# A change to a kernel

A Trainium2 kernel in raw Bass. Each change is traced through the code before it is run; then its result is given, and at the end why.

## The inputs

The reference program's inputs, by name, type and shape:

~~~text
x: float32 [4, 256, 128]
ctx_1024: float32 [4, 512, 128]
mask_1xSxS2_bk1: bool [1, 256, 512]
L0_xattn_Wq: float32 [128, 1024]
L0_xattn_bq: float32 [1024]
L0_xattn_Wk: float32 [128, 1024]
L0_xattn_bk: float32 [1024]
L0_xattn_Wv: float32 [128, 1024]
L0_xattn_bv: float32 [1024]
L0_xattn_Wo: float32 [1024, 128]
L0_xattn_bo: float32 [128]
L0_ffn_w_gate: float32 [128, 8]
L0_ffn_b_gate: float32 [8]
L0_ffn_W1: float32 [8, 128, 512]
L0_ffn_b1: float32 [8, 512]
L0_ffn_W2: float32 [8, 512, 128]
L0_ffn_b2: float32 [8, 128]
~~~

## The kernel

This version passes the check below. Parts that the changes do not touch are left out, as marked.

~~~python
from contextlib import ExitStack
import concourse.bass as bass
from concourse import mybir
from concourse.alu_op_type import AluOpType as ALU
ACT = mybir.ActivationFunctionType
AX = mybir.AxisListType
F32 = mybir.dt.float32
BF16 = mybir.dt.bfloat16
I32 = mybir.dt.int32
U8 = mybir.dt.uint8
P = 128
BANK = 512
TAIL = 64
MASKED = -1e30
HUGE = 3e38
EPS = 1e-5
def xattn_moe(nc, x, ctx_in, mask, Wq, bq, Wk, bk, Wv, bv, Wo, bo,
              w_gate, b_gate, W1, b1, W2, b2, out):
    B, S, D = x.shape
    SK = ctx_in.shape[1]
    HD = Wq.shape[1]
    DH = 64
    H = HD // DH
    E = w_gate.shape[1]
    F = W1.shape[2]
    QT = S // P
    NT = B * QT
    N = NT * P
    FT = HD // P
    HC = F // P
    SCALE = DH ** -0.5
# ... lines 32 to 37 stand in the diff
    with ExitStack() as stack:
        def sb(name, shape, dt=F32):
            return stack.enter_context(nc.sbuf_tensor(name, shape, dt))
        def sem(name):
            return stack.enter_context(nc.semaphore(name))
        banks = [stack.enter_context(nc.psum_tensor(f"bank{i}", [P, BANK], F32)) for i in range(8)]
        score_bank = [[banks[0], banks[1]], [banks[2], banks[3]]]
        turn_bank = [banks[4], banks[5]]
# ... lines 46 to 52 stand in the diff
        ctx_all = sb("ctx_all", [P, SK // P, D])
        wq_sb = sb("wq_sb", [P, HD])
        wk_sb = sb("wk_sb", [P, HD])
        wv_sb = sb("wv_sb", [P, HD])
# ... lines 57 to 61 left out
        bg_wide = sb("bg_wide", [P, 1, E])
# ... lines 63 to 65 left out
        ident = sb("ident", [P, P])
        ident_bf = sb("ident_bf", [P, P], BF16)
        ones = sb("ones", [P, P])
        ones_bf = sb("ones_bf", [P, P], BF16)
        before = sb("before", [P, P], BF16)
        minus_half = sb("minus_half", [P, NT])
        falling = sb("falling", [P, QT, E])
# ... lines 73 to 77 left out
        stats = sb("stats", [P, NT, nc.vector.BN_STATS_DIM])
        mean_var = sb("mean_var", [P, NT, nc.vector.BN_AGGR_DIM])
        var_eps = sb("var_eps", [P, NT])
        rstd = sb("rstd", [P, NT])
        normed = sb("normed", [P, NT, D])
# ... lines 83 to 92 left out
        ctx_T = sb("ctx_T", [P, BANK])
# ... lines 94 to 98 left out
        VO_BLOCKS = H * SK // P
        vo = sb("vo", [P, VO_BLOCKS, D])
# ... lines 101 to 105 left out
        stats2 = sb("stats2", [P, QT, nc.vector.BN_STATS_DIM])
        mean_var2 = sb("mean_var2", [P, QT, nc.vector.BN_AGGR_DIM])
        var_eps2 = sb("var_eps2", [P, QT])
        rstd2 = sb("rstd2", [P, QT])
        token_rows = sb("token_rows", [P, NT, ROW])
        normed2 = sb("normed2", [P, QT, D])
        normed2_T = sb("normed2_T", [P, S])
        logits = sb("logits", [P, QT, E])
        below_max = sb("below_max", [P, QT, E])
        exps = sb("exps", [P, QT, E])
        gate_neg_max = sb("gate_neg_max", [P, QT])
        gate_sum = sb("gate_sum", [P, QT])
        candidates = sb("candidates", [P, QT, E])
        chosen = sb("chosen", [P, QT])
        onehot = sb("onehot", [P, QT, E], BF16)
        seen = sb("seen", [P, E], BF16)
        ranks = sb("ranks", [P, QT, E])
        rank = sb("rank", [P, QT])
        row_of = sb("row_of", [P, NT], I32)
# ... lines 125 to 142 left out
        results = flat[:, TILES * (ROW + P + D):TILES * (ROW + P + 2 * D)].rearrange("p (t d) -> p t d", d=D)
        w1_stage = zero_padded[:, 0:3 * F].rearrange("p (i f) -> p i f", i=3)
        hidden = zero_padded[:, 3 * F:5 * F].rearrange("p (i f) -> p i f", i=2)
        b1_stage = sb("b1_stage", [P, 3, HC])
# ... lines 147 to 165 stand in the diff
        slot_ready, turned, turn_drained = sem("slot_ready"), sem("turned"), sem("turn_drained")
        staged, hid_filled, relu_done = sem("staged"), sem("hid_filled"), sem("relu_done")
        y_filled, plus_ready, result_ready, result_scattered = map(sem, ("y_filled", "plus_ready", "result_ready", "result_scattered"))
        tokens_ready = sem("tokens_ready")
        def semaphores(name):
            return {signal: sem(f"{name}_{signal}") for signal in (
                "ctx_loaded", "mask_ready", "filled", "drained", "odd_drained", "scored", "max_ready",
# ... lines 173 to 180 left out
        def steps(W):
            rotation = [work_bank, turn_bank[0], turn_bank[1]]
            turn = 0
            def rotating(stages):
                nonlocal turn
                for stage in stages:
                    yield "work", stage, rotation[turn % 3]
                    turn += 1
            keys = [("k", m) for m in range(0, FT, 1 if W == SK else 2)]
# ... lines 190 to 215 stand in the diff
                        if g == 0 and j == 1 and b >= 1:
                            yield "normalise", b - 1
                        if room:
                            yield "work", room.pop(0), work_bank
# ... lines 220 to 222 left out
                        if g == 0 and j == 1 and b >= 1:
                            yield "h_T", b - 1
                        if g == 0 and j == 0 and b >= 2:
                            yield "rank", b - 2
                        if room:
# ... lines 228 to 237 stand in the diff
                    yield "turn", held, 0
# ... lines 239 to 248 stand in the diff
                count += kind == "work"
                if kind == "work" and at == stage:
                    return count
# ... lines 252 to 258 stand in the diff
                             ctx_in.rearrange("(c r) k d -> r k c d", r=2)[r, SK - TAIL:SK, :, :]).then_inc(tail_loaded, 16)
            sp.dma_start(wk_sb[:], Wk).then_inc(wk_loaded, 16)
            sp.dma_start(wv_sb[:], Wv).then_inc(wv_loaded, 16)
            sp.dma_start(wo_sb[:], Wo.rearrange("(m p) d -> p m d", p=P)).then_inc(wo_loaded, 16)
            sp.dma_start(wg_sb[:], w_gate).then_inc(router_loaded, 16)
            sp.dma_start(bg_wide[:], b_gate.partition_broadcast(P).unsqueeze(1)).then_inc(router_loaded, 16)
            sp.wait_ge(more_consts, 2)
            sp.dma_start(regions[0:SPARE * P, :].rearrange("(t p) d -> p t d", p=P),
                         empty_row[:].to_broadcast([P, SPARE, ROW])).then_inc(regions_cleared, 16)
            sp.dma_start(regions[N:(E + 1) * N, :].rearrange("(t p) d -> p t d", p=P),
                         empty_row[:].to_broadcast([P, E * NT, ROW])).then_inc(regions_cleared, 16)
            sp.dma_start(w1_sb[:], W1.rearrange("e d f -> d e f")).then_inc(experts_loaded, 16)
            sp.dma_start(w2_sb[:].rearrange("p e (c d) -> p e c d", d=D),
                         W2.rearrange("e (c p) d -> p e c d", p=P)).then_inc(experts_loaded, 16)
            sp.dma_start(b2_wide[:], b2.partition_broadcast(P)).then_inc(experts_loaded, 16)
            sp.wait_ge(flag_ready, 1)
            flag = sp.value_load(short_flag[0:1, 0:1], min_val=0, max_val=1)
            with sp.If(flag == 0):
                for b in range(B):
                    if b:
                        sp.wait_ge(full["drained"], work_until(SK, ("ctx", b - 1)))
                    sp.dma_start(ctx_all[:], ctx_in[b].rearrange("(t p) d -> p t d", p=P)).then_inc(full["ctx_loaded"], 16)
            sp.wait_ge(table_ready, 1)
            sp.wait_ge(scattered, 16 * NT)
            for i in range(TILES):
                row = sp.value_load(first_row[0:1, i:i + 1], min_val=0, max_val=(E + 1) * N - P)
                sp.dma_start(tile_rows[:, i, :], regions[bass.ds(row, P), :]).then_inc(tile_loaded[i], 16)
        @block.gpsimd
        def _(pool):
            pool.memset(ident[:], 0.0).then_inc(cleared, 1)
            pool.memset(ones[:], 1.0).then_inc(consts_made, 1)
            pool.memset(minus_half[:], -0.5).then_inc(consts_made, 1)
            pool.wait_ge(cleared, 1)
# ... lines 292 to 302 stand in the diff
            pool.memset(empty_row[:, :, INDEX], float(N)).then_inc(more_consts, 1)
            pool.iota(falling[:], [[0, QT], [-1, E]], base=E, channel_multiplier=0,
                      allow_small_or_imprecise_dtypes=True).then_inc(more_consts, 1)
# ... lines 306 to 313 left out
            pool.memset(seen[:], 0.0).then_inc(more_consts, 1)
            pool.wait_ge(more_consts, 1)
            pool.affine_select(out=before[:], in_=ones_bf[:], compare_op=ALU.is_gt, fill=0.0, base=0,
# ... lines 317 to 334 stand in the diff
                HB = heads_a_bank(W)
                for j in range(QT):
                    hidden_keys = mask_u8[:, j, SK - W:SK].unsqueeze(1).to_broadcast([P, HB, W])
                    last = pool.tensor_scalar(mask_bias[:, j, :].rearrange("p (h w) -> p h w", w=W),
                                              hidden_keys, MASKED, None, ALU.mult)
                last.then_inc(signals["mask_ready"], 1)
                for kind, at, *rest in steps(W):
                    if kind == "inverse":
                        n, r = number(W, *at), rest[0]
                        pool.wait_ge(signals["inv_ready"], 2 * n + r + 1)
                        p = probs[:, n % 2, r, :].rearrange("p (h w) -> p h w", w=W)
                        inv = inv_sum[:, n % 2, r, 0:HB].unsqueeze(2).to_broadcast([P, HB, W])
                        pool.tensor_tensor(p, p, inv, ALU.mult).then_inc(signals["normalised"], 1)
# ... lines 348 to 351 left out
            pool.wait_ge(flag_ready, 1)
            flag = pool.value_load(short_flag[0:1, 0:1], min_val=0, max_val=1)
            with pool.If(flag == 1):
# ... lines 355 to 362 stand in the diff
                pool.wait_ge(tokens_ready, i + 1)
                pool.wait_ge(result_ready, i + 1)
                pool.indirect_dma_start(out=out_rows, out_offset=bass.IndirectOffsetOnAxis(ap=token_of[:, i:i + 1], axis=0),
# ... lines 366 to 382 left out
        def _(act):
            act.dma_start(bias_rows[0:FT, :], bq.rearrange("(m p) -> m p", p=P)).then_inc(biases_loaded, 16)
            act.dma_start(bias_rows[FT:2 * FT, :], bk.rearrange("(m p) -> m p", p=P)).then_inc(biases_loaded, 16)
            act.dma_start(bias_rows[2 * FT:3 * FT, :], bv.rearrange("(m p) -> m p", p=P)).then_inc(biases_loaded, 16)
            act.dma_start(bias_rows[3 * FT:NB, :], b1.rearrange("e (c p) -> (e c) p", p=P)).then_inc(biases_loaded, 16)
            act.dma_start(wq_sb[:], Wq).then_inc(wq_loaded, 16)
            act.dma_start(bo_wide[:], bo.partition_broadcast(P).unsqueeze(1)).then_inc(bo_loaded, 16)
# ... lines 390 to 398 stand in the diff
            def attention(W, signals):
                HB = heads_a_bank(W)
                width = SK if W == SK else B * W
                def exponentials(n, r):
                    act.wait_ge(signals["max_ready"], 2 * n + r + 1)
                    if n >= 2:
                        act.wait_ge(signals["turn_filled"], 2 * (n - 2) + r + 1)
# ... lines 406 to 410 left out
                    last.then_inc(signals["exp_done"], 1)
                def odd_heads(stage, bank, count):
                    act.wait_ge(signals["filled"], count)
# ... lines 414 to 422 left out
                    last.then_inc(signals["odd_drained"], 1)
                count = 0
# ... lines 425 to 433 left out
            act.wait_ge(flag_ready, 1)
            flag = act.value_load(short_flag[0:1, 0:1], min_val=0, max_val=1)
            with act.If(flag == 1):
# ... lines 437 to 443 stand in the diff
            def relu(i):
                act.wait_ge(hid_filled, i + 1)
                if i >= 2:
# ... lines 447 to 463 left out
        def _(pe):
            def queries(bank, b, m0):
                for m in range(m0, m0 + 2):
# ... lines 467 to 473 stand in the diff
                pe.wait_ge(normed_ready, i + 1)
# ... lines 475 to 514 stand in the diff
                count = turns = odd = 0
                free_when = {}
                count_at = {}
                def claim(bank, *reads):
                    for signal, value in free_when.get(id(bank), ()):
                        pe.wait_ge(signal, value)
                    free_when[id(bank)] = reads
                def work(stage, bank):
                    nonlocal count, odd
                    count += 1
                    count_at[stage] = count
                    kv = stage[0] in ("k", "v")
# ... lines 527 to 545 stand in the diff
                                             ctx_T[:, 0:width], start=True, stop=True)
                    elif stage[0] == "q":
                        last = queries(bank, *stage[1:])
                    else:
                        _, b, c = stage
                        if c == 0:
                            pe.wait_ge(signals["drained"], max(n for s, n in count_at.items() if s[0] == "v"))
                            pe.wait_ge(signals["odd_drained"], odd)
                            if b == 0:
                                pe.wait_ge(wo_loaded, 16)
                        for k in range(4):
                            blk = c * 4 + k
                            if W == SK:
                                h, t = blk // (SK // P), blk % (SK // P)
                                m, values = h // 2, kv_full[:, h // 2, h % 2, t * P:(t + 1) * P]
                            else:
                                m, values = blk, v_short[:, blk, b, :, :].rearrange("p r k -> p (r k)")
                            last = pe.matmul(bank[:, k * D:(k + 1) * D], values, wo_sb[:, m, :], start=True, stop=True)
                    last.then_inc(signals["filled"], 1)
                def score(b, j, g):
                    n = number(W, b, j, g)
                    if n == 0:
                        pe.wait_ge(consts_made, 4)
# ... lines 569 to 575 stand in the diff
                        bank = score_bank[n % 2][r]
                        if n >= 2:
                            pe.wait_ge(signals["exp_done"], 2 * (n - 2) + r + 1)
# ... lines 579 to 589 left out
                        last.then_inc(signals["scored"], 1)
# ... lines 591 to 599 left out
                def output(b, j, g):
                    if g == 0:
                        if b or j:
                            pe.wait_ge(x1_ready, b * QT + j)
                        if j == 0:
                            pe.wait_ge(signals["drained"], count_at["vo", b, 2 * groups(W) - 1])
                    base = 0 if W == SK else (b % 2) * 8
                    for r in range(2):
                        pe.wait_ge(signals["turn_drained"], turns - 1 + r)
# ... lines 609 to 613 left out
                    last.then_inc(signals["out_filled"], 1)
                for kind, at, *rest in steps(W):
                    if kind == "work":
                        work(at, rest[0])
                    elif kind == "score":
                        score(*at)
                    elif kind == "turn":
                        turn(*at, rest[0])
# ... lines 622 to 634 stand in the diff
            with pe.If(flag == 1):
# ... lines 636 to 649 stand in the diff
                pe.wait_ge(slot_ready, i + 1)
                pe.transpose(banks[4 + i % 2][:, 0:P], slot_normed[:, i, :], ident[:]).then_inc(turned, 1)
            def hidden_tile(i):
# ... lines 653 to 691 left out
        def _(dve):
            def chained(signal):
                links = 0
                def after(instruction):
                    nonlocal links
                    links += 1
                    instruction.then_inc(signal, 1)
                    dve.wait_ge(signal, links)
                return after
# ... lines 701 to 726 stand in the diff
                bias = bq_scaled[:, m:m + 2].unsqueeze(2).to_broadcast([P, 2, S])
# ... lines 728 to 789 stand in the diff
                count = 0
                after = chained(signals["dve_done"])
                def work(stage, bank):
                    nonlocal count
                    count += 1
                    dve.wait_ge(signals["filled"], count)
# ... lines 796 to 802 stand in the diff
                        bias = bias_T[0:DH, col:col + many].unsqueeze(2).to_broadcast([DH, many, width])
                        if W == SK:
                            to = kv_full[0:DH, stage[1]:stage[1] + 1, 0, :]
# ... lines 806 to 815 left out
                    elif stage[0] == "q":
                        last = drain_queries(bank, *stage[1:])
                    else:
                        _, b, c = stage
# ... lines 820 to 823 left out
                for kind, at, *rest in steps(W):
# ... lines 825 to 837 left out
                    elif kind == "turn":
                        turns += 1
                        dve.wait_ge(signals["turn_filled"], turns)
                        dve.tensor_copy(probs_T[:, rest[0], :], turn_bank[rest[0]][:]).then_inc(signals["turn_drained"], 1)
                    elif kind == "inverse":
                        n, r = number(W, *at), rest[0]
                        dve.wait_ge(signals["exp_done"], 2 * n + r + 1)
                        dve.reciprocal(inv_sum[:, n % 2, r, 0:HB], row_sum[:, n % 2, r, 0:HB]).then_inc(signals["inv_ready"], 1)
                    elif kind == "out":
                        b, j, g = at
                        if g == groups(W) - 1:
                            if b == 0 and j == 0:
                                dve.wait_ge(x_bo_ready, 1)
                            dve.wait_ge(signals["out_filled"], number(W, *at) + 1)
                            dve.scalar_tensor_tensor(out=token_rows[:, b * QT + j, 0:D], in0=out_bank[:, 0:D],
# ... lines 853 to 861 stand in the diff
                        drain_normed(at)
                    elif kind == "logits":
                        choose(at, after)
                    elif kind == "rank":
                        place(at, after)
            dve.wait_ge(flag_ready, 1)
            flag = dve.value_load(short_flag[0:1, 0:1], min_val=0, max_val=1)
            with dve.If(flag == 1):
# ... lines 870 to 883 stand in the diff
            after(dve.tensor_tensor(pairs[:], tiles_of[:].unsqueeze(1).to_broadcast([1, E, E]), upto[:], ALU.mult))
            after(dve.tensor_reduce(end_of[:], pairs[:], AX.X, ALU.add))
            after(dve.tensor_tensor(passed[:], tile_index[:], end_of[:].unsqueeze(1).to_broadcast([1, TILES, E]), ALU.is_ge))
# ... lines 887 to 892 left out
            dve.scalar_tensor_tensor(out=first_row[:], in0=first_f[:], scalar=-float(P), in1=row_f[:], op0=ALU.mult,
                                     op1=ALU.add).then_inc(table_ready, 1)
# ... lines 895 to 959 left out
~~~

## The check

Each version is built for the chip and then run in the instruction-level simulator with its race detector on. The run must end, and the outputs must be finite and agree with the reference within bounds. A version can fail by a data race, a semaphore race, a deadlock, NaN or inf, wrong values, a read of memory that it has not written, or a refusal by the build. The simulator fills memory that was never written with NaN and refuses most reads of bytes that still belong to an earlier tile. The race detector takes semaphore waits and drains, with what follows from them, as order. Queue order serves between TensorE's matmuls and transposes, except in the row-tile case below; on another engine it does not order a compute instruction's write after an earlier compute instruction's read, whatever the distance. It also counts as data races, when nothing orders them, two engines on one PSUM bank and 32-partition quadrant, reads included; two matmuls from different row tiles of one tiling mode into one bank and quadrant; and two Pool instructions in which different Q7 cores both read or both write the same 16 partitions, the cores being counted from each operand's start partition. A wait on an engine's compute instruction covers its earlier compute instructions. Most reads of SBUF or PSUM bytes last written under another tensor's name are refused, padding included.

## Change 1, to the kernel above

~~~diff
--- before.py
+++ after.py
@@ -32,6 +32,7 @@
     MEAN, RSTD, PROB, INDEX = D, D + 1, D + 2, D + 3
     ROW = D + 4
     TILES = NT + E - 1
+    ROUTED = [[QT * b + j for j in range(QT)] for b in range(B - 1)] + [[QT * (B - 1) + j] for j in range(QT)]
     SPARE = TILES - NT
     DVE_ZEROS = FT * SK * 5 // 8
     assert D == P and FT * 2 == H and QT == 2 and F == BANK and SPARE * P <= N
@@ -46,7 +47,8 @@
         work_bank = banks[6]
         out_bank = banks[7]
         x_bank = turn_bank
-        q0_bank = banks[0:4]
+        q0_bank = banks[0:3]
+        tail_bank = banks[3]
         x_tok = sb("x_tok", [P, B, QT, D])
         mask_u8 = sb("mask_u8", [P, QT, SK], U8)
         ctx_tail = sb("ctx_tail", [P, 2, D])
@@ -147,19 +149,23 @@
         token_of = sb("token_of", [P, TILES], I32)
         out_rows = out.rearrange("b s d -> (b s) d")
         regions = nc.dram_tensor("regions", [(E + 1) * N, ROW], F32).ap()
-        x_loaded, mask_loaded, tail_loaded, biases_loaded = map(sem, ("x_loaded", "mask_loaded", "tail_loaded", "biases_loaded"))
+        x_loaded = [sem("x_loaded0"), sem("x_loaded1")]
+        mask_loaded, tail_loaded, biases_loaded = map(sem, ("mask_loaded", "tail_loaded", "biases_loaded"))
         wq_loaded, wk_loaded, wv_loaded, wo_loaded, bo_loaded = map(sem, ("wq_loaded", "wk_loaded", "wv_loaded", "wo_loaded", "bo_loaded"))
         router_loaded, experts_loaded = sem("router_loaded"), sem("experts_loaded")
         cleared, consts_made, more_consts = sem("cleared"), sem("consts_made"), sem("more_consts")
         var_ready, rstd_ready, normed_ready, x_bo_ready = map(sem, ("var_ready", "rstd_ready", "normed_ready", "x_bo_ready"))
+        tail_filled, tail_drained = sem("tail_filled"), sem("tail_drained")
         bias_filled, bias_ready, flag_filled = sem("bias_filled"), sem("bias_ready"), sem("flag_filled")
         x_filled, x_drained, q0_filled, q0_drained = map(sem, ("x_filled", "x_drained", "q0_filled", "q0_drained"))
         far_min_ready, flag_ready, zeros_ready = sem("far_min_ready"), sem("flag_ready"), sem("zeros_ready")
         dve_done = sem("dve_done")
         x1_ready = sem("x1_ready")
         var2_ready, rstd2_ready, h_ready = sem("var2_ready"), sem("rstd2_ready"), sem("h_ready")
-        router_filled, router_drained = sem("router_filled"), sem("router_drained")
+        normed2_filled, normed2_drained, logits_filled, logits_drained, ranks_filled, ranks_drained = map(
+            sem, ("normed2_filled", "normed2_drained", "logits_filled", "logits_drained", "ranks_filled", "ranks_drained"))
         gate_max_ready, gate_sum_ready = sem("gate_max_ready"), sem("gate_sum_ready")
+        counts_filled = sem("counts_filled")
         onehot_ready, seen_ready, rows_ready, table_ready = map(sem, ("onehot_ready", "seen_ready", "rows_ready", "table_ready"))
         regions_cleared, scattered = sem("regions_cleared"), sem("scattered")
         tile_loaded = [sem(f"tile_loaded{i}") for i in range(TILES)]
@@ -190,26 +196,28 @@
             values = [("v", m) for m in range(0, FT, 1 if W == SK else 2)]
             held = None
             for b in range(B):
+                room = []
                 if W == SK:
-                    room = []
                     yield from rotating([("ctx", b)] + values + [("vo", b, c) for c in range(2 * groups(W))] + keys)
-                    if b:
-                        yield from rotating([("q", b, m) for m in range(0, FT, 2)])
+                    yield from rotating([("q", b, m) for m in range(0, FT, 2)][-1 if b == 0 else 0:])
+                elif b == 0:
+                    yield from rotating(keys + [("q", 0, FT - 2)])
                 else:
                     room = [("vo", b, 0), ("vo", b, 1)] + [("q", b + 1, m) for m in range(0, FT, 2) if b + 1 < B]
-                    if b == 0:
-                        yield from rotating([("ctx", 0)] + keys)
                 for j in range(QT):
                     for g in range(groups(W)):
                         now = (b, j, g)
                         yield "score", now
+                        if W != SK and b == 0 and j == 1:
+                            yield from rotating(values + [("vo", 0, 0), ("vo", 0, 1)])
                         yield "exp", now, 0
+                        yield "exp", now, 1
                         if W != SK and b == 0 and j == 0:
-                            yield from rotating(values[:2])
-                            yield "exp", now, 1
-                            yield from rotating(values[2:])
-                        else:
-                            yield "exp", now, 1
+                            yield from rotating([("q", 1, m) for m in range(0, FT, 2)])
+                            yield "inverse", now, 0
+                            yield "inverse", now, 1
+                            held = now
+                            continue
                         if held:
                             yield "turn", held, 0
                             yield "turn", held, 1
@@ -228,10 +236,15 @@
                             yield "work", room.pop(0), turn_bank[0]
                         if g == 0 and j == 0 and b >= 1 and W != SK:
                             yield "ln2", b - 1
+                        if g == 0 and j == 1 and b == B - 1:
+                            yield "ln2", b
+                            yield "logits", b - 1
+                            yield "normalise", b
+                            yield "h_T", b
                         yield "inverse", now, 1
                         if room:
                             yield "work", room.pop(0), turn_bank[1]
-                        if g == 0 and j == 1 and b >= 1:
+                        if g == 0 and j == 1 and 1 <= b < B - 1:
                             yield "logits", b - 1
                         held = now
                 if W == SK or b == B - 1:
@@ -239,10 +252,13 @@
                     yield "turn", held, 1
                     if b == B - 1:
                         yield "rank", b - 1
+                        yield "logits", b
                     yield "out", held
                     if b < B - 1:
                         yield "ln2", b
                     held = None
+            yield "rank", B - 1
+            yield "ln2", B
         def work_until(W, stage):
             count = 0
             for kind, at, *_ in steps(W):
@@ -252,7 +268,9 @@
         block = stack.enter_context(nc.Block())
         @block.sync
         def _(sp):
-            sp.dma_start(x_tok[:], x.rearrange("b (p j) d -> p b j d", j=QT)).then_inc(x_loaded, 16)
+            for i in range(2):
+                sp.dma_start(x_tok[:, 2 * i:2 * i + 2, :, :],
+                             x.rearrange("b (p j) d -> p b j d", j=QT)[:, 2 * i:2 * i + 2, :, :]).then_inc(x_loaded[i], 16)
             sp.dma_start(mask_u8[:], mask[0].rearrange("(p j) k -> p j k", j=QT)).then_inc(mask_loaded, 16)
             for r in range(2):
                 sp.dma_start(ctx_tail[r * TAIL:(r + 1) * TAIL, :, :],
@@ -292,11 +310,13 @@
             pool.affine_select(out=ident[:], in_=ident[:], compare_op=ALU.not_equal, fill=1.0, base=0,
                                pattern=[[-1, P]], channel_multiplier=1).then_inc(consts_made, 1)
             pool.memset(zero_padded[:, 0:FT * SK], 0.0).then_inc(zeros_ready, 1)
+            pool.wait_ge(consts_made, 3)
+            for i in range(2):
+                c = slice(i * NT // 2, (i + 1) * NT // 2)
+                pool.wait_ge(var_ready, i + 1)
+                pool.tensor_tensor(rstd[:, c], var_eps[:, c], minus_half[:, c], ALU.pow).then_inc(rstd_ready, 1)
+            pool.tensor_copy(ident_bf[:], ident[:]).then_inc(consts_made, 1)
             pool.memset(zero_padded[:, FT * SK + DVE_ZEROS:2 * FT * SK], 0.0).then_inc(zeros_ready, 1)
-            pool.wait_ge(consts_made, 3)
-            pool.wait_ge(var_ready, 1)
-            pool.tensor_tensor(rstd[:], var_eps[:], minus_half[:], ALU.pow).then_inc(rstd_ready, 1)
-            pool.tensor_copy(ident_bf[:], ident[:]).then_inc(consts_made, 1)
             pool.memset(empty_row[:], 0.0).then_inc(cleared, 1)
             pool.memset(ones_bf[:], 1.0).then_inc(more_consts, 1)
             pool.wait_ge(cleared, 2)
@@ -317,18 +337,20 @@
                                pattern=[[1, P]], channel_multiplier=-1).then_inc(more_consts, 1)
             pool.affine_select(out=upto[:], in_=ones[0:1, 0:E * E].rearrange("p (e k) -> p e k", k=E), compare_op=ALU.is_ge,
                                fill=0.0, base=0, pattern=[[1, E], [-1, E]], channel_multiplier=0).then_inc(more_consts, 1)
-            pool.wait_ge(x_loaded, 16)
+            pool.wait_ge(x_loaded[0], 16)
+            pool.wait_ge(x_loaded[1], 16)
             pool.wait_ge(bo_loaded, 16)
             pool.tensor_tensor(x_bo[:], x_tok[:].rearrange("p b j d -> p (b j) d"), bo_wide[:].to_broadcast([P, NT, D]),
                                ALU.add).then_inc(x_bo_ready, 1)
-            def second_deviation(b):
-                pool.wait_ge(var2_ready, b + 1)
-                pool.tensor_tensor(rstd2[:], var_eps2[:], minus_half[:, 0:QT], ALU.pow).then_inc(rstd2_ready, 1)
-            def scatter_rows(b):
-                if b == 0:
+            def second_deviation(k):
+                n = len(ROUTED[k])
+                pool.wait_ge(var2_ready, k + 1)
+                pool.tensor_tensor(rstd2[:, 0:n], var_eps2[:, 0:n], minus_half[:, 0:n], ALU.pow).then_inc(rstd2_ready, 1)
+            def scatter_rows(k):
+                if k == 0:
                     pool.wait_ge(regions_cleared, 32)
-                pool.wait_ge(rows_ready, b + 1)
-                for t in range(QT * b, QT * (b + 1)):
+                pool.wait_ge(rows_ready, k + 1)
+                for t in ROUTED[k]:
                     pool.indirect_dma_start(out=regions, out_offset=bass.IndirectOffsetOnAxis(ap=row_of[:, t:t + 1], axis=0),
                                             in_=token_rows[:, t, :], in_offset=None).then_inc(scattered, 16)
             def attention(W, signals):
@@ -355,8 +377,7 @@
                 attention(TAIL, short)
             with pool.Else():
                 attention(SK, full)
-            second_deviation(B - 1)
-            scatter_rows(B - 1)
+            scatter_rows(B)
             def scatter_result(i):
                 pool.wait_ge(tile_loaded[i], 16)
                 pool.tensor_copy(token_of[:, i:i + 1], tile_rows[:, i, INDEX:INDEX + 1]).then_inc(tokens_ready, 1)
@@ -390,9 +411,9 @@
             for i in range(2):
                 act.wait_ge(x_filled, i + 1)
                 act.activation(normed_T[:, i * BANK:(i + 1) * BANK], x_bank[i][:], ACT.Copy).then_inc(x_drained, 1)
-            def gate_sums(b):
-                act.wait_ge(gate_max_ready, b + 1)
-                for j in range(QT):
+            def gate_sums(k):
+                act.wait_ge(gate_max_ready, k + 1)
+                for j in range(len(ROUTED[k])):
                     last = act.activation(exps[:, j, :], logits[:, j, :], ACT.Exp, bias=gate_neg_max[:, j:j + 1],
                                           accum_out=gate_sum[:, j:j + 1])
                 last.then_inc(gate_sum_ready, 1)
@@ -437,7 +458,7 @@
                 attention(TAIL, short)
             with act.Else():
                 attention(SK, full)
-            gate_sums(B - 1)
+            gate_sums(B)
             def turned_rows(i):
                 act.wait_ge(turned, i + 1)
                 act.activation(rows_T[:, i * P:(i + 1) * P], banks[4 + i % 2][:, 0:P], ACT.Copy).then_inc(turn_drained, 1)
@@ -467,7 +488,12 @@
                     last = pe.matmul(bank[:, (m - m0) * S:(m - m0 + 1) * S], wq_sb[:, m * P:(m + 1) * P],
                                      normed_T[:, b * S:(b + 1) * S], start=True, stop=True)
                 return last
+            def warm_up(products):
+                for _ in range(products):
+                    last = pe.matmul(banks[0][:, 0:P], ones[:], ones[:], start=True, stop=True)
+                return last
             pe.wait_ge(consts_made, 3)
+            warm_up(8)
             pe.wait_ge(biases_loaded, 64)
             pe.transpose(work_bank[:, 0:NB], bias_rows[:], ident[0:NB, 0:NB]).then_inc(bias_filled, 1)
             for i in range(2):
@@ -475,40 +501,46 @@
                 for t in range(4):
                     last = pe.transpose(x_bank[i][:, t * P:(t + 1) * P], normed[:, i * 4 + t, :], ident[:])
                 last.then_inc(x_filled, 1)
+                if i == 0:
+                    pe.wait_ge(tail_loaded, 32)
+                    for t in range(2):
+                        last = pe.transpose(tail_bank[:, t * P:(t + 1) * P], ctx_tail[:, t, :], ident[:])
+                    last.then_inc(tail_filled, 1)
             pe.wait_ge(far_min_ready, 1)
             pe.matmul(out_bank[0:1, 0:1], far_min[:], ones[:, 0:1], start=True, stop=True).then_inc(flag_filled, 1)
             pe.wait_ge(wq_loaded, 16)
-            for i in range(FT // 2):
+            for i in range(FT // 2 - 1):
                 pe.wait_ge(x_drained, 1)
                 queries(q0_bank[i], 0, 2 * i).then_inc(q0_filled, 1)
             pe.wait_ge(x_drained, 2)
             pe.wait_ge(bias_ready, 1)
-            def transpose_rows(b):
-                pe.wait_ge(h_ready, b + 1)
-                for j in range(QT):
+            pe.wait_ge(tail_drained, 1)
+            def transpose_rows(k):
+                pe.wait_ge(h_ready, k + 1)
+                for j in range(len(ROUTED[k])):
                     last = pe.transpose(work_bank[:, j * P:(j + 1) * P], normed2[:, j, :], ident[:])
-                last.then_inc(router_filled, 1)
-            def gate_logits(b):
-                if b == 0:
+                last.then_inc(normed2_filled, 1)
+            def gate_logits(k):
+                if k == 0:
                     pe.wait_ge(router_loaded, 32)
-                pe.wait_ge(router_drained, 3 * b + 1)
-                for j in range(QT):
+                pe.wait_ge(normed2_drained, k + 1)
+                for j in range(len(ROUTED[k])):
                     last = pe.matmul(work_bank[:, j * E:(j + 1) * E], normed2_T[:, j * P:(j + 1) * P], wg_sb[:],
                                      start=True, stop=True)
-                last.then_inc(router_filled, 1)
-            def expert_ranks(b):
-                if b == 0:
+                last.then_inc(logits_filled, 1)
+            def expert_ranks(k):
+                if k == 0:
                     pe.wait_ge(more_consts, 10)
-                pe.wait_ge(onehot_ready, b + 1)
-                if b:
-                    pe.wait_ge(seen_ready, b)
-                for j in range(QT):
+                pe.wait_ge(onehot_ready, k + 1)
+                if k:
+                    pe.wait_ge(seen_ready, k)
+                for j in range(len(ROUTED[k])):
                     ranked = work_bank[:, j * E:(j + 1) * E]
                     pe.matmul(ranked, before[:], onehot[:, j, :], start=True, stop=False)
                     for i in range(j):
                         pe.matmul(ranked, ones_bf[:], onehot[:, i, :], start=False, stop=False)
                     last = pe.matmul(ranked, ones_bf[:], seen[:], start=False, stop=True)
-                last.then_inc(router_filled, 1)
+                last.then_inc(ranks_filled, 1)
             def attention(W, signals):
                 HB = heads_a_bank(W)
                 width = SK if W == SK else B * W
@@ -527,19 +559,15 @@
                     odd += kv
                     claim(bank, (signals["drained"], count), *([(signals["odd_drained"], odd)] if kv else []))
                     if stage[0] == "ctx":
-                        if W == SK:
-                            pe.wait_ge(signals["ctx_loaded"], 16 * (stage[1] + 1))
-                            for t in range(SK // P):
-                                last = pe.transpose(bank[:, t * P:(t + 1) * P], ctx_all[:, t, :], ident[:])
-                        else:
-                            pe.wait_ge(tail_loaded, 32)
-                            for t in range(2):
-                                last = pe.transpose(bank[:, t * P:(t + 1) * P], ctx_tail[:, t, :], ident[:])
+                        pe.wait_ge(signals["ctx_loaded"], 16 * (stage[1] + 1))
+                        for t in range(SK // P):
+                            last = pe.transpose(bank[:, t * P:(t + 1) * P], ctx_all[:, t, :], ident[:])
                     elif kv:
                         weights = wk_sb if stage[0] == "k" else wv_sb
                         if stage[1] == 0:
                             pe.wait_ge(wk_loaded if stage[0] == "k" else wv_loaded, 16)
-                            pe.wait_ge(signals["drained"], max(n for s, n in count_at.items() if s[0] == "ctx"))
+                            if W == SK:
+                                pe.wait_ge(signals["drained"], max(n for s, n in count_at.items() if s[0] == "ctx"))
                         for i in range(BANK // width):
                             m = stage[1] + i
                             last = pe.matmul(bank[:, i * width:(i + 1) * width], weights[:, m * P:(m + 1) * P],
@@ -569,7 +597,7 @@
                         pe.wait_ge(signals["mask_ready"], 1)
                     if g == 0 and j == 0:
                         if b == 0:
-                            pe.wait_ge(q0_drained, FT // 2)
+                            pe.wait_ge(q0_drained, FT // 2 - 1)
                         pe.wait_ge(signals["drained"], max(n for s, n in count_at.items() if s[0] == "k" or s[:2] == ("q", b)))
                         pe.wait_ge(signals["odd_drained"], odd)
                     for r in range(2):
@@ -622,13 +650,13 @@
                     elif kind == "out":
                         output(*at)
                     elif kind == "h_T":
-                        claim(work_bank, (router_drained, 3 * at + 1))
+                        claim(work_bank, (normed2_drained, at + 1))
                         transpose_rows(at)
                     elif kind == "logits":
-                        claim(work_bank, (router_drained, 3 * at + 2))
+                        claim(work_bank, (logits_drained, at + 1))
                         gate_logits(at)
                     elif kind == "rank":
-                        claim(work_bank, (router_drained, 3 * at + 3))
+                        claim(work_bank, (ranks_drained, at + 1))
                         expert_ranks(at)
             pe.wait_ge(flag_ready, 1)
             flag = pe.value_load(short_flag[0:1, 0:1], min_val=0, max_val=1)
@@ -636,14 +664,15 @@
                 attention(TAIL, short)
             with pe.Else():
                 attention(SK, full)
-            pe.wait_ge(router_drained, 3 * (B - 1))
-            transpose_rows(B - 1)
-            gate_logits(B - 1)
-            pe.wait_ge(router_drained, 3 * (B - 1) + 2)
-            expert_ranks(B - 1)
-            pe.wait_ge(router_drained, 3 * B)
-            pe.wait_ge(seen_ready, B)
-            pe.matmul(work_bank[0:1, 0:E], ones_bf[:, 0:1], seen[:], start=True, stop=True).then_inc(router_filled, 1)
+            warm_up(8)
+            pe.wait_ge(ranks_drained, B)
+            transpose_rows(B)
+            gate_logits(B)
+            pe.wait_ge(logits_drained, B + 1)
+            expert_ranks(B)
+            pe.wait_ge(ranks_drained, B + 1)
+            pe.wait_ge(seen_ready, B + 1)
+            pe.matmul(work_bank[0:1, 0:E], ones_bf[:, 0:1], seen[:], start=True, stop=True).then_inc(counts_filled, 1)
             def turn_rows(i):
                 if i >= 2:
                     pe.wait_ge(turn_drained, i - 1)
@@ -701,26 +730,33 @@
             after = chained(dve_done)
             dve.memset(zero_padded[:, FT * SK:FT * SK + DVE_ZEROS], 0.0).then_inc(zeros_ready, 1)
             x_flat = x_tok[:].rearrange("p b j d -> p (b j) d")
-            dve.wait_ge(x_loaded, 16)
-            for t in range(NT):
-                last = dve.bn_stats(stats[:, t, :], x_flat[:, t, :])
-            after(last)
-            for t in range(NT):
-                last = dve.bn_aggr(mean_var[:, t, :], stats[:, t, :])
-            after(last)
-            dve.tensor_scalar(var_eps[:], mean_var[:, :, 1], EPS, None, ALU.add).then_inc(var_ready, 1)
+            for i in range(2):
+                tiles = range(i * NT // 2, (i + 1) * NT // 2)
+                dve.wait_ge(x_loaded[i], 16)
+                for t in tiles:
+                    last = dve.bn_stats(stats[:, t, :], x_flat[:, t, :])
+                after(last)
+                for t in tiles:
+                    last = dve.bn_aggr(mean_var[:, t, :], stats[:, t, :])
+                after(last)
+                c = slice(tiles[0], tiles[-1] + 1)
+                dve.tensor_scalar(var_eps[:, c], mean_var[:, c, 1], EPS, None, ALU.add).then_inc(var_ready, 1)
+            def normalise_half(i):
+                dve.wait_ge(rstd_ready, i + 1)
+                for t in range(i * NT // 2, (i + 1) * NT // 2):
+                    last = dve.tensor_scalar(normed[:, t, :], x_flat[:, t, :], mean_var[:, t, 0:1], rstd[:, t:t + 1],
+                                             ALU.subtract, ALU.mult)
+                last.then_inc(normed_ready, 1)
+            normalise_half(0)
             dve.wait_ge(mask_loaded, 16)
             dve.tensor_reduce(far_min[:], mask_u8[:, :, 0:SK - TAIL], AX.XY, ALU.min).then_inc(far_min_ready, 1)
             dve.wait_ge(bias_filled, 1)
             dve.tensor_copy(bias_T[:], work_bank[:, 0:NB]).then_inc(bias_ready, 1)
-            dve.wait_ge(rstd_ready, 1)
-            for t in range(NT):
-                last = dve.tensor_scalar(normed[:, t, :], x_flat[:, t, :], mean_var[:, t, 0:1], rstd[:, t:t + 1],
-                                         ALU.subtract, ALU.mult)
-                if t % 4 == 3:
-                    last.then_inc(normed_ready, 1)
+            normalise_half(1)
             dve.wait_ge(bias_ready, 1)
             dve.tensor_scalar(bq_scaled[:], bias_T[:, 0:FT], SCALE, None, ALU.mult).then_inc(bias_ready, 1)
+            dve.wait_ge(tail_filled, 1)
+            dve.tensor_copy(ctx_T[:, 0:B * TAIL], tail_bank[:, 0:B * TAIL]).then_inc(tail_drained, 1)
             dve.wait_ge(flag_filled, 1)
             dve.tensor_scalar(short_flag[:], out_bank[0:1, 0:1], float(P), None, ALU.is_equal).then_inc(flag_ready, 1)
             def drain_queries(bank, b, m):
@@ -728,62 +764,66 @@
                 return dve.scalar_tensor_tensor(out=q_T[:, b % 2, m:m + 2, :], in0=bank[:].rearrange("p (m s) -> p m s", s=S),
                                                 scalar=SCALE, in1=bias, op0=ALU.mult, op1=ALU.add)
             dve.wait_ge(bias_ready, 2)
-            for i in range(FT // 2):
+            for i in range(FT // 2 - 1):
                 dve.wait_ge(q0_filled, i + 1)
                 drain_queries(q0_bank[i], 0, 2 * i).then_inc(q0_drained, 1)
-            def second_statistics(b):
-                for j in range(QT):
-                    dve.wait_ge(x1_ready, QT * b + j + 1)
-                    last = dve.bn_stats(stats2[:, j, :], token_rows[:, QT * b + j, 0:D])
-                return last
-            def second_aggregate():
-                for j in range(QT):
+            def second_statistics(k, after):
+                for j, t in enumerate(ROUTED[k]):
+                    dve.wait_ge(x1_ready, t + 1)
+                    last = dve.bn_stats(stats2[:, j, :], token_rows[:, t, 0:D])
+                after(last)
+                for j in range(len(ROUTED[k])):
                     last = dve.bn_aggr(mean_var2[:, j, :], stats2[:, j, :])
-                return last
-            def second_variance():
-                dve.tensor_scalar(var_eps2[:], mean_var2[:, :, 1], EPS, None, ALU.add).then_inc(var2_ready, 1)
-            def second_normalise(b):
-                dve.wait_ge(rstd2_ready, b + 1)
-                if b:
-                    dve.wait_ge(router_filled, 3 * (b - 1) + 1)
-                for j in range(QT):
-                    last = dve.tensor_scalar(normed2[:, j, :], token_rows[:, QT * b + j, 0:D], mean_var2[:, j, 0:1],
+                after(last)
+                n = len(ROUTED[k])
+                dve.tensor_scalar(var_eps2[:, 0:n], mean_var2[:, 0:n, 1], EPS, None, ALU.add).then_inc(var2_ready, 1)
+            def second_normalise(k):
+                dve.wait_ge(rstd2_ready, k + 1)
+                if k:
+                    dve.wait_ge(normed2_filled, k)
+                for j, t in enumerate(ROUTED[k]):
+                    last = dve.tensor_scalar(normed2[:, j, :], token_rows[:, t, 0:D], mean_var2[:, j, 0:1],
                                              rstd2[:, j:j + 1], ALU.subtract, ALU.mult)
                 last.then_inc(h_ready, 1)
-                dve.tensor_copy(token_rows[:, QT * b:QT * (b + 1), MEAN], mean_var2[:, :, 0])
-                dve.tensor_copy(token_rows[:, QT * b:QT * (b + 1), RSTD], rstd2[:])
-            def drain_normed(b):
-                dve.wait_ge(router_filled, 3 * b + 1)
-                dve.tensor_copy(normed2_T[:], work_bank[:, 0:S]).then_inc(router_drained, 1)
-            def wide(column):
-                return column.unsqueeze(2).to_broadcast([P, QT, E])
-            def choose(b, after):
-                if b == 0:
+                t, n = ROUTED[k][0], len(ROUTED[k])
+                dve.tensor_copy(token_rows[:, t:t + n, MEAN], mean_var2[:, 0:n, 0])
+                dve.tensor_copy(token_rows[:, t:t + n, RSTD], rstd2[:, 0:n])
+            def drain_normed(k):
+                n = len(ROUTED[k])
+                dve.wait_ge(normed2_filled, k + 1)
+                dve.tensor_copy(normed2_T[:, 0:n * P], work_bank[:, 0:n * P]).then_inc(normed2_drained, 1)
+            def wide(column, n):
+                return column[:, 0:n].unsqueeze(2).to_broadcast([P, n, E])
+            def choose(k, after):
+                n = len(ROUTED[k])
+                if k == 0:
                     dve.wait_ge(more_consts, 10)
                     dve.wait_ge(router_loaded, 32)
-                dve.wait_ge(router_filled, 3 * b + 2)
-                dve.tensor_tensor(logits[:], work_bank[:, 0:QT * E].rearrange("p (j e) -> p j e", e=E),
-                                  bg_wide[:].to_broadcast([P, QT, E]), ALU.add).then_inc(router_drained, 1)
-                dve.wait_ge(router_drained, 3 * b + 2)
-                dve.tensor_reduce(gate_neg_max[:], logits[:], AX.X, ALU.max, negate=True).then_inc(gate_max_ready, 1)
-                dve.wait_ge(gate_max_ready, b + 1)
-                after(dve.tensor_tensor(below_max[:], logits[:], wide(gate_neg_max[:]), ALU.add))
-                after(dve.scalar_tensor_tensor(out=candidates[:], in0=below_max[:], scalar=0.0, in1=falling[:],
-                                               op0=ALU.is_equal, op1=ALU.mult))
-                after(dve.tensor_reduce(chosen[:], candidates[:], AX.X, ALU.max))
-                dve.tensor_tensor(onehot[:], falling[:], wide(chosen[:]), ALU.is_equal).then_inc(onehot_ready, 1)
-                dve.wait_ge(gate_sum_ready, b + 1)
-                after(dve.reciprocal(token_rows[:, QT * b:QT * (b + 1), PROB], gate_sum[:]))
-            def place(b, after):
-                dve.wait_ge(router_filled, 3 * b + 3)
-                dve.tensor_tensor(ranks[:], work_bank[:, 0:QT * E].rearrange("p (j e) -> p j e", e=E), onehot[:],
-                                  ALU.mult).then_inc(router_drained, 1)
-                dve.wait_ge(router_drained, 3 * b + 3)
-                after(dve.tensor_reduce(rank[:], ranks[:], AX.X, ALU.add))
-                dve.scalar_tensor_tensor(out=row_of[:, QT * b:QT * (b + 1)], in0=chosen[:], scalar=float(N), in1=rank[:],
+                dve.wait_ge(logits_filled, k + 1)
+                dve.tensor_tensor(logits[:, 0:n, :], work_bank[:, 0:n * E].rearrange("p (j e) -> p j e", e=E),
+                                  bg_wide[:].to_broadcast([P, n, E]), ALU.add).then_inc(logits_drained, 1)
+                dve.wait_ge(logits_drained, k + 1)
+                dve.tensor_reduce(gate_neg_max[:, 0:n], logits[:, 0:n, :], AX.X, ALU.max, negate=True).then_inc(gate_max_ready, 1)
+                dve.wait_ge(gate_max_ready, k + 1)
+                after(dve.tensor_tensor(below_max[:, 0:n, :], logits[:, 0:n, :], wide(gate_neg_max, n), ALU.add))
+                after(dve.scalar_tensor_tensor(out=candidates[:, 0:n, :], in0=below_max[:, 0:n, :], scalar=0.0,
+                                               in1=falling[:, 0:n, :], op0=ALU.is_equal, op1=ALU.mult))
+                after(dve.tensor_reduce(chosen[:, 0:n], candidates[:, 0:n, :], AX.X, ALU.max))
+                dve.tensor_tensor(onehot[:, 0:n, :], falling[:, 0:n, :], wide(chosen, n), ALU.is_equal).then_inc(onehot_ready, 1)
+            def place(k, after):
+                t, n = ROUTED[k][0], len(ROUTED[k])
+                dve.wait_ge(gate_sum_ready, k + 1)
+                after(dve.reciprocal(token_rows[:, t:t + n, PROB], gate_sum[:, 0:n]))
+                dve.wait_ge(ranks_filled, k + 1)
+                dve.tensor_tensor(ranks[:, 0:n, :], work_bank[:, 0:n * E].rearrange("p (j e) -> p j e", e=E),
+                                  onehot[:, 0:n, :], ALU.mult).then_inc(ranks_drained, 1)
+                dve.wait_ge(ranks_drained, k + 1)
+                after(dve.tensor_reduce(rank[:, 0:n], ranks[:, 0:n, :], AX.X, ALU.add))
+                dve.scalar_tensor_tensor(out=row_of[:, t:t + n], in0=chosen[:, 0:n], scalar=float(N), in1=rank[:, 0:n],
                                          op0=ALU.mult, op1=ALU.add).then_inc(rows_ready, 1)
-                after(dve.tensor_tensor(seen[:], seen[:], onehot[:, 0, :], ALU.add))
-                dve.tensor_tensor(seen[:], seen[:], onehot[:, 1, :], ALU.add).then_inc(seen_ready, 1)
+                for j in range(n - 1):
+                    after(dve.tensor_tensor(seen[:], seen[:], onehot[:, j, :], ALU.add))
+                dve.tensor_tensor(seen[:], seen[:], onehot[:, n - 1, :], ALU.add).then_inc(seen_ready, 1)
             def attention(W, signals):
                 HB = heads_a_bank(W)
                 width = SK if W == SK else B * W
@@ -796,7 +836,7 @@
                     if stage[0] == "ctx":
                         last = dve.tensor_copy(ctx_T[:, 0:width], bank[:, 0:width])
                     elif stage[0] in ("k", "v"):
-                        if count == 2:
+                        if stage[1] == 0:
                             dve.wait_ge(zeros_ready, 3)
                         many = BANK // width
                         col = (FT if stage[0] == "k" else 2 * FT) + stage[1]
@@ -853,9 +893,7 @@
                                                      scalar=dead_row[:, j:j + 1], in1=x_bo[:, b * QT + j, :],
                                                      op0=ALU.add, op1=ALU.add).then_inc(x1_ready, 1)
                     elif kind == "ln2":
-                        after(second_statistics(at))
-                        after(second_aggregate())
-                        second_variance()
+                        second_statistics(at, after)
                     elif kind == "normalise":
                         second_normalise(at)
                     elif kind == "h_T":
@@ -870,14 +908,11 @@
                 attention(TAIL, short)
             with dve.Else():
                 attention(SK, full)
-            after(second_statistics(B - 1))
-            after(second_aggregate())
-            second_variance()
-            second_normalise(B - 1)
-            drain_normed(B - 1)
-            choose(B - 1, after)
-            place(B - 1, after)
-            dve.wait_ge(router_filled, 3 * B + 1)
+            second_normalise(B)
+            drain_normed(B)
+            choose(B, after)
+            place(B, after)
+            dve.wait_ge(counts_filled, 1)
             after(dve.tensor_copy(counts[:], work_bank[0:1, 0:E]))
             after(dve.tensor_tensor(pairs[:], counts[:].unsqueeze(2).to_broadcast([1, E, E]), thresholds[:], ALU.is_gt))
             after(dve.tensor_reduce(tiles_of[:], pairs[:], AX.X, ALU.add))
~~~

### Trace

**Step 1. Hunks in order.**
- `ROUTED` lists the token tiles of each routing group.
- `q0_bank` shrinks to banks 0–2, and `tail_bank` is bank 3.
- `x_loaded` becomes two semaphores. `tail_*` are new; `counts_filled` and six router semaphores replace `router_filled`/`router_drained`.
- `steps`: the short path loses `ctx`; the last query pair of batch 0, the queries of batch 1, the values and `vo` of batch 0 move; the last batch's routing is split.
- SP loads `x_tok` in two halves.
- Pool computes `rstd` in halves, before its second zero memset; `second_deviation` and `scatter_rows` go by group.
- ACT: `gate_sums` by group.
- PE: `warm_up`, tail transposes, three early query products, routing by group.
- DVE: statistics in halves, copy of `tail_bank` into `ctx_T`, the `zeros_ready` condition, routing by group.

**Step 2. Sizes.** `normed[:, i * 4 + t, :]` over two trips gives NT = 8, so B = 4 with QT = 2 and S = 256. The old `q0_bank` of four gives FT = 8, and `BANK // width` gives 1 on the full path, so SK = 512. `ROUTED` is [0,1], [2,3], [4,5], [6], [7], groups 0 to 4.

**Step 3. Start of the kernel: can the halves block or race?** DVE's trip i waits `x_loaded[i]`, and tiles 0–3 are batches 0–1, the first DMA's. It raises `var_ready` to 1, then 2. Pool waits `consts_made` 3 (ones, minus_half, ident), then `var_ready` i+1, and writes disjoint halves of `rstd`. `normalise_half(i)` waits `rstd_ready` i+1. `mean_var` is covered by `after(last)`. Pool's order has no wait on anything behind `normalise_half`, so no cycle forms. `x_bo` waits both loads.

**Step 4. Tail transposes: is there a cycle?** PE: bias transpose, `normed_ready` 1, four transposes, `tail_loaded` 32, two transposes into bank 3, `normed_ready` 2. DVE: half 0, far_min, `bias_filled`, half 1, `tail_filled`, copy. Each wait is on something earlier in the other queue. PE waits `tail_drained` 1 before attention, so `ctx_T` is written before the key products and bank 3 is drained before score n = 1 uses it. On the full path the next DVE write of `ctx_T` waits `filled`, which follows that PE wait, so the two writes are ordered.

**Step 5. Early queries and banks.** The loop runs i = 0, 1, 2 on banks 0–2 and raises `q0_drained` to 3; score waits `FT // 2 - 1` = 3. The pair m = 6 is `("q", 0, 6)`, on both paths; `[-1 if b == 0 else 0:]` keeps just it for b = 0. Score's maximum includes `s[:2] == ("q", b)`, so its drain is awaited. Turn banks were emptied by ACT (`x_drained` 2), the work bank by `bias_ready` 1.

**Step 6. Could `warm_up` collide in bank 0?** The first call has no earlier reader, and PE has waited `consts_made` 3, so `ones` is written. The second call follows attention. Bank 0 holds even n, r = 0: last n = 6 on the short path, 62 on the full. The exp of that score feeds DVE's inverse (`exp_done`), Pool's product (`inv_ready`), then `normalised`. The turn's own wait is in lines 591–599, left out and unchanged; PE issues that turn before the call. The read is over if that wait is the one the data needs.

**Step 7. Short-path steps by hand.** The rotation is work, t0, t1: k0, k2, k4, k6 take w, t0, t1, w; q(0,6) t0. Score 0, exps 0, then q(1,0..6) on t1, w, t0, t1; inverses; `continue`. Nothing held is skipped, since `held` was None and `room` is empty. At j = 1: score 1, v0..v6 on w, t0, t1, w, both `vo` on t0, t1, exps 1, turns of n = 0. `claim` waits `drained` and, for k and v, `odd_drained`. `vo` c = 0 waits all values. ACT reaches the odd values after exps 0, which need only score 0. Score 2 waits `exp_done` of n = 0, and exps 2 wait `turn_filled` of n = 0, issued in the j = 1 trip. For b = 1 and 2 `room` holds six stages and two trips pop three each; b = 3 holds two.

**Step 8. `zeros_ready`.** With `ctx` gone, k0 is count 1, so DVE's old test `count == 2` would be late; `stage[1] == 0` fixes it, and on the full path v0 still waits. Pool's second memset now lies after `rstd`, so `rstd_ready` no longer covers it for ACT's odd-head writes. That code, lines 414–422 and 425–433, is left out; no guess is made.

**Step 9. Last batch, j = 1: does DVE or PE wait on the future?** DVE: normalise 2, drain 2, ln2 3, choose 2, normalise 3, drain 3, inverse r = 1. Group 3 is tile 6 and needs `x1_ready` 7. The `out` of the held tile is in lines 220–222, left out, but the printed `ln2, b - 1` at j = 0 needs the same order in the same trip. Pool raises `rstd2_ready` to 4 after `var2_ready` 4, having no later wait in front. PE: h_T 2, logits 2, h_T 3; their claims wait `normed2_drained` 3, then `logits_drained` 3. Choose 2 no longer waits for ACT's sum, which moved to `place`. No cycle.

**Step 10. Can group 3 overwrite what group 2 needs?** `normed2`: normalise 3 waits `normed2_filled` 3. `normed2_T`: drain 3 waits `normed2_filled` 4, issued after logits 2 on PE. `onehot`, `chosen`, `gate_sum` and `logits`: rank 2 is yielded before logits 3, and `place(2)` waits `gate_sum_ready` 3 and `ranks_filled` 3. `rstd2`: Pool's write follows `var2_ready`, behind DVE's copies of group 2.

**Step 11. A group of one tile.** In `place(3)` the loop `range(n - 1)` is empty, so no `after` follows the read of `chosen` and `rank` for `row_of`. The next write of `chosen` is in `choose(4)`, behind the `after` waits of `second_statistics(4)` and of `choose(4)` itself. A wait on a later DVE instruction covers the earlier ones, so both the read and the `seen` update are ordered.

**Step 12. The tail.** Steps end with rank 3 and `ln2, B`. PE waits `ranks_drained` 4, `h_ready` 5, `normed2_drained` 5, `logits_drained` 5, `ranks_drained` 5 and `seen_ready` 5; DVE raises each five times. `counts_filled` goes to 1 and DVE waits 1. Scatters total 2+2+2+1+1 = 8, matching SP's `16 * NT`. Stale names do not remain in printed lines.

**Step 13. Values and PSUM.** Group sizes slice every operand by n, and tile 7's rank adds `seen` including tile 6, so the ranks stay the same. In `expert_ranks` each group is started and finished before the next; the Trainium skill's PSUM page warns of two groups open at once in one bank and quadrant.

**Step 14. Weighing.** No printed line shows a fault. The riskiest new access is the second `warm_up` on bank 0, closed by the chain from `exp_done` to the turn before it; the remaining doubt is ACT's unseen wait for the zeros. The forecast is a pass.

Verdict before the run: it passes the check (chance of passing: 82 in 100).

### Result

The version passed the check.

## Why change 1 passed

A near version failed with a data race:

~~~text
PsumBankConflict: PSUM bank conflict (core 0): PE WRITE(bank7) and the earlier DVE READ(bank7) both use PSUM bank 7, partitions 0-31, and nothing orders them: the earlier instruction is DVE instruction #202 and engine PE is only synchronized with DVE instructions through #201.
[cut]
~~~

From that version to this one:

~~~diff
--- before.py
+++ after.py
@@ -491,5 +491,5 @@
             def warm_up(products):
                 for _ in range(products):
-                    last = pe.matmul(out_bank[:, 0:P], ones[:], ones[:], start=True, stop=True)
+                    last = pe.matmul(banks[0][:, 0:P], ones[:], ones[:], start=True, stop=True)
                 return last
             pe.wait_ge(consts_made, 3)
~~~

The weak place is the second `warm_up(8)`, after attention: TensorE writes 128 columns of a bank, on all partitions, with no `claim`.

The near version wrote `out_bank`, bank 7. Before that call PE waits, in `expert_ranks(3)`, for `onehot_ready` 4. DVE raises it in `choose(3)` and only then reads bank 7 for the last "out", in the `scalar_tensor_tensor` that makes `token_rows`. That fits #201 and #202, likely those two; the message names no lines. The first `warm_up` has no earlier DVE read of the bank.

`pe.matmul(banks[0][:, 0:P], ...)` avoids this. Bank 0 was last scored at n = 6 (short path) or 62 (full path). DVE's inverse for that n and r = 1, whose step is printed, waits `exp_done` 2 * n + 2, which counts the r = 0 exps too, and stands before `choose(3)`, so the `onehot_ready` 4 wait carries that order to PE. The exps in turn waited `max_ready`.

The rule is in the message and the check: two engines on one bank and quadrant need an order. The Trainium skill's PSUM page agrees, with `PSUM_COLLISION`. The near version on a chip: not run.

The trace in hindsight. The forecast was right. Step 6 decided it, by asking whether `warm_up` could collide in bank 0. 

Step 6 closed on a wait in left-out lines, "if that wait is the one the data needs", and step 14 repeated that chain. The printed chain, inverse to `onehot_ready` 4, would have closed it without them. Step 8 left ACT's wait for the zeros open, and step 9 inferred the place of `out`, which lies in left-out lines, from the printed `ln2`. The pass settles those doubts for the path that ran in the simulator; which path that was is not printed.

To carry over. When filler matmuls are added on TensorE, list the last access, read or write, of each other engine to the bank they write, and for each find a PE wait on that instruction, on a later compute instruction of its engine, or on something that waited for one of these. A wait on the DVE instruction just before the read is not enough.
